# A change to a kernel

A Trainium2 kernel in raw Bass. Each change is traced through the code before it is run; then its result is given, and at the end why.

## The inputs

From the reference program:

~~~python
kernel_name = 'mk_dlrm_tower_d1_rec_r8_5889e6'
~~~

The reference program's inputs, by name, type and shape:

~~~text
dense_ctx: float32 [512, 16]
ids: int32 [512, 32]
tbl_0: float32 [1250, 64]
tbl_1: float32 [1250, 64]
tbl_2: float32 [12500, 64]
tbl_3: float32 [1250, 64]
tbl_4: float32 [12500, 64]
tbl_5: float32 [1250, 64]
tbl_6: float32 [12500, 64]
tbl_7: float32 [1250, 64]
tbl_8: float32 [1000, 64]
tbl_9: float32 [12500, 64]
tbl_10: float32 [125000, 64]
tbl_11: float32 [1250, 64]
tbl_12: float32 [1250, 64]
tbl_13: float32 [12500, 64]
tbl_14: float32 [12500, 64]
tbl_15: float32 [125000, 64]
tbl_16: float32 [1250, 64]
tbl_17: float32 [1000, 64]
tbl_18: float32 [1250, 64]
tbl_19: float32 [125000, 64]
tbl_20: float32 [1250, 64]
tbl_21: float32 [1000, 64]
tbl_22: float32 [1250, 64]
tbl_23: float32 [12500, 64]
tbl_24: float32 [1250, 64]
tbl_25: float32 [1250, 64]
tbl_26: float32 [1250, 64]
tbl_27: float32 [1250, 64]
tbl_28: float32 [1250, 64]
tbl_29: float32 [1250, 64]
tbl_30: float32 [1250, 64]
tbl_31: float32 [1250, 64]
W_top1: float32 [272, 512]
b_top1: float32 [512]
W_top2: float32 [512, 256]
b_top2: float32 [256]
W_top3: float32 [256, 1]
L0_rec_kernel: float32 [64, 496, 64]
L0_rec_W: float32 [256, 496]
L0_rec_b: float32 [256]
~~~

## The kernel

This version passes the check below.

~~~python
from contextlib import ExitStack
import concourse.bass as bass
from concourse import mybir
F32 = mybir.dt.float32
U32 = mybir.dt.uint32
I32 = mybir.dt.int32
ALU = mybir.AluOpType
ACT = mybir.ActivationFunctionType
P = 128
BATCH = 512
FIELDS = 32
EMB = 64
D1 = 256
CTX = 16
H1, H2 = 512, 256
BT = BATCH // P
CHUNKS = FIELDS // 2
SET = 4
FIRST_FIELDS = [8, 17, 21, 26, 27, 28, 29, 30]
ID_ROWS = [(0, slice(8, 18, 9)), (2, slice(21, 22)), (3, slice(26, 31))]
ONE_HOTS = len(FIRST_FIELDS) // 2
PICK = [(8, 10)] * 3 + [(10, 0)] * 5
PICK_ORDER = [(c, r, f) for c in range(ONE_HOTS) for r in range(10) for f in (2 * c, 2 * c + 1) if r < PICK[f][0]]
LAST_PICK = [max(n for n, pick in enumerate(PICK_ORDER) if pick[0] == c) for c in range(ONE_HOTS)]
FIELD = FIRST_FIELDS + [f for f in range(FIELDS) if f not in FIRST_FIELDS]
V_ROWS = 125
PER = 10
RUN = 4
OH_RING = 6
GROUP = []
for c in range(CHUNKS):
    across = [(c, False, [[(i, 2 * c), (i, 2 * c + 1)] for i in (2 * a, 2 * a + 1)]) for a in range(c)]
    within = [(c, True, [[(2 * a + 1, 2 * a), (2 * a + 2, 2 * a + 3)] for a in (c - 3, c - 1)])] if c % SET == SET - 1 else []
    at = (1 - len(GROUP)) % RUN
    GROUP += across[:at] + within + across[at:]
GROUPS = len(GROUP)
NT = 2 * GROUPS
WITHIN = [g for g in range(GROUPS) if GROUP[g][1]]
FIRST_GROUP = [min(g for g in range(GROUPS) if GROUP[g][0] == c) if c else 0 for c in range(CHUNKS)]
BLOCK, BLOCK_OF = [], []
for g, (_, within, tiles) in enumerate(GROUP):
    BLOCK_OF.append(len(BLOCK))
    if within:
        BLOCK.append(((2 * g + 1, (1, ), tiles[1][1][0]), (2 * g, (0, ), tiles[0][0][0])))
        BLOCK.append(((2 * g, (1, ), tiles[0][1][0]), (2 * g + 1, (0, ), tiles[1][0][0])))
    else:
        BLOCK.append(((2 * g, (0, 1), tiles[0][0][0]), (2 * g + 1, (0, 1), tiles[1][0][0])))
BLOCKS = len(BLOCK)
KS = 8
SLICES = BLOCKS // KS
MATRICES = [BLOCK[s * KS + k][half] for s in range(SLICES) for half in range(2) for k in range(KS)]
NM = len(MATRICES)
FIRST_CHUNK = [min(GROUP[g][0] for g in range(GROUPS) if BLOCK_OF[g] >= s * KS) for s in range(SLICES)]
COLS = 4
SLOTS = 16
WINS = -(-NT // (COLS * SLOTS))
REDUCES = NT // COLS
CTX_ROWS = 96
K_EARLY = 4
DMA_ROWS = 112
T_RING = 3
PROD_RING = RUN + 2
G_RING = 8
LEAD = 3
ROWS_RING = 4
FLIGHT = 2
REST = 320
HALF = BATCH // 2
def pair_index(i, j):
    return i * FIELDS - i * (i + 1) // 2 + (j - i - 1)
def reduced_after(g):
    return range(max(0, (g - RUN - 1) // 2), (g - 1) // 2) if g % RUN == 1 else range(0)
def plan():
    steps, chunks = [], 0
    for g in range(GROUPS):
        while chunks < CHUNKS and (chunks < max(2, ONE_HOTS) or g >= FIRST_GROUP[chunks] - min(LEAD, (chunks - 1) // 2)):
            steps.append(("fill", chunks))
            chunks += 1
        steps.append(("group", g))
    return steps
def build(nc, ids, ids_t, iota, pick, tables, kern, w_pairs, b_int, ctx_rows, w_ctx_rows, w1, b1, w2, b2, w3, ident, selector, out):
    steps = plan()
    with ExitStack() as ctx:
        def sb(name, shape, dt=F32):
            return ctx.enter_context(nc.sbuf_tensor(name, shape, dt))
        def sem(name):
            return ctx.enter_context(nc.semaphore(name))
        ids_sb = sb("ids_sb", [P, BT, FIELDS], U32)
        id_rows = sb("id_rows", [2 * ONE_HOTS, BATCH], I32)
        id_rows_f = sb("id_rows_f", [2 * ONE_HOTS, BATCH])
        ids_bc = sb("ids_bc", [V_ROWS, 2 * ONE_HOTS, BATCH])
        iota_sb = sb("iota_sb", list(iota.shape))
        gathered = sb("gathered", [P, G_RING, BT, 2 * EMB])
        x_sb = sb("x_sb", [P, CHUNKS, BATCH])
        own_sb = sb("own_sb", [P, SET // 2, BATCH])
        k_sb = sb("k_sb", [P, BLOCKS, P])
        spare = k_sb[0:V_ROWS, BLOCKS // 2:].rearrange("p g m -> p (g m)")
        one_hot = spare[:, 0:OH_RING * BATCH].rearrange("p (r n) -> p r n", n=BATCH)
        table_sb = spare[:, OH_RING * BATCH:OH_RING * BATCH + 2 * ONE_HOTS * PER * EMB].rearrange(
            "p (f r e) -> p f r e", r=PER, e=EMB)
        prod = sb("prod", [P, PROD_RING, 2, BATCH])
        pair_sums = sb("pair_sums", [P, WINS, BATCH])
        ident_sb = sb("ident_sb", [P, P])
        sel_sb = sb("sel_sb", [P, 2 * 32 - 2])
        w_pairs_sb = sb("w_pairs_sb", [P, WINS, D1])
        ctx_sb = sb("ctx_sb", [P, BATCH])
        w_ctx_sb = sb("w_ctx_sb", [P, H1])
        w1_sb = sb("w1_sb", [P, D1 // P, H1])
        w2_sb = sb("w2_sb", [P, H1 // P, H2])
        w3_sb = sb("w3_sb", [P, H2 // P])
        w3_wide = sb("w3_wide", [P, H2 // P, 32])
        b_int_sb = sb("b_int_sb", [P, D1 // P])
        b1_sb = sb("b1_sb", [P, H1 // P])
        b2_sb = sb("b2_sb", [P, H2 // P])
        y_sb = sb("y_sb", [P, P])
        rest_sb = sb("rest_sb", [P, REST])
        z_sb = own_sb[:, 0:2]
        h1_sb = prod[:, 0:2].rearrange("p a b n -> p (a b) n")
        h2_sb = prod[:, 2]
        t_ps = ctx.enter_context(nc.psum_tensor("t_ps", [P, T_RING, 2, BATCH], F32))
        tp_ps = ctx.enter_context(nc.psum_tensor("tp_ps", [P, BATCH], F32))
        sum_ps = ctx.enter_context(nc.psum_tensor("sum_ps", [P, BATCH], F32))
        ids_ps = [t_ps[0:V_ROWS, f // 2 % T_RING, f % 2, :] for f in range(2 * ONE_HOTS)]
        z_ps = [tp_ps[:], t_ps[:, (GROUPS - 3) % T_RING, 1, :]]
        y_ps = t_ps[:, (GROUPS - 3) % T_RING, 0, 0:P]
        h1_ps = [t_ps[:, g % T_RING, h, :] for g in (GROUPS - 2, GROUPS - 1) for h in range(2)]
        h2_ps = [[bank[:, 0:HALF] for bank in banks] for banks in ((sum_ps, tp_ps), h1_ps[0:2])]
        ids_in = sem("ids_in")
        iota_in = sem("iota_in")
        id_rows_in = sem("id_rows_in")
        id_rows_ready = sem("id_rows_ready")
        ids_spread = sem("ids_spread")
        ids_kept = sem("ids_kept")
        sel_in = sem("sel_in")
        picks_in = [sem(f"picks_in{f}") for f in range(2 * ONE_HOTS)]
        ident_in = sem("ident_in")
        late_in = sem("late_in")
        w3_cleared = sem("w3_cleared")
        w3_ready = sem("w3_ready")
        k_in = [sem(f"k_in{s}") for s in range(SLICES)]
        rows_in = [sem(f"rows_in{r}") for r in range(ROWS_RING)]
        one_hot_ready = sem("one_hot_ready")
        one_hot_used = sem("one_hot_used")
        filled = sem("filled")
        x_ready = sem("x_ready")
        t_ready = sem("t_ready")
        prod_ready = sem("prod_ready")
        prod_used = sem("prod_used")
        window_kept = sem("window_kept")
        z_done = sem("z_done")
        z_kept_a = sem("z_kept_a")
        z_kept_v = sem("z_kept_v")
        h1_done = sem("h1_done")
        h1_kept_a = sem("h1_kept_a")
        h1_kept_v = sem("h1_kept_v")
        h2_done = sem("h2_done")
        h2_kept_a = sem("h2_kept_a")
        h2_kept_v = sem("h2_kept_v")
        y_done = sem("y_done")
        rested = sem("rested")
        y_kept = sem("y_kept")
        stored = sem("stored")
        block = ctx.enter_context(nc.Block())
        LATE = [(w_pairs_sb[:], w_pairs), (w1_sb[:], w1[0:D1].rearrange("(k p) n -> p k n", p=P)),
                (w2_sb[:], w2.rearrange("(k p) n -> p k n", p=P)), (ctx_sb[0:CTX_ROWS], ctx_rows),
                (ctx_sb[CTX_ROWS:CTX_ROWS + CTX], ctx_rows[0:CTX]), (w_ctx_sb[0:CTX_ROWS], w_ctx_rows),
                (w_ctx_sb[CTX_ROWS:CTX_ROWS + CTX], w_ctx_rows[0:CTX]),
                (w3_sb[:], w3), (b_int_sb[:], b_int), (b1_sb[:], b1), (b2_sb[:], b2)]
        n_late = 16 * len(LATE)
        @block.sync
        def _(sp):
            sp.dma_start(ids_sb[:], ids.bitcast(U32).rearrange("(t p) f -> p t f", p=P)).then_inc(ids_in, 16)
            sp.dma_start(ident_sb[:], ident).then_inc(ident_in, 16)
            for f, field in enumerate(FIRST_FIELDS):
                if f == 4:
                    sp.wait_ge(one_hot_ready, OH_RING)
                per = PICK[f][0]
                table = tables[field].rearrange("(p r) e -> p (r e)", r=per)
                for rows in (slice(0, DMA_ROWS), slice(DMA_ROWS, V_ROWS)):
                    sp.dma_start(table_sb[rows, f, 0:per].rearrange("p r e -> p (r e)"), table[rows]).then_inc(picks_in[f], 16)
            sp.dma_start(sel_sb[:], selector).then_inc(sel_in, 16)
            for s in range(SLICES):
                if s == 1:
                    sp.wait_ge(filled, 1)
                if s == 2:
                    sp.wait_ge(filled, ONE_HOTS)
                if s >= K_EARLY:
                    sp.wait_ge(filled, max(ONE_HOTS, FIRST_CHUNK[s] - 3))
                if FIRST_CHUNK[s] >= 9 and FIRST_CHUNK[s - 1] < 9:
                    for dst, src in LATE:
                        sp.dma_start(dst, src).then_inc(late_in, 16)
                for half in range(2):
                    n = (2 * s + half) * KS * P
                    sp.dma_start(k_sb[half * EMB:(half + 1) * EMB, KS * s:KS * (s + 1), :].rearrange("p g m -> p (g m)"),
                                 kern[:, n:n + KS * P]).then_inc(k_in[s], 16)
            sp.wait_ge(y_kept, 1)
            sp.dma_start(out.rearrange("(t n) a -> t (n a)", t=BT), y_sb[::32, :]).then_inc(stored, 16)
            sp.wait_ge(stored, 16)
        @block.gpsimd
        def _(pool):
            pool.memset(w3_wide[:], 0.0).then_inc(w3_cleared, 1)
            pool.wait_ge(ids_in, 16)
            for n in range(CHUNKS - ONE_HOTS):
                if n >= G_RING:
                    pool.wait_ge(filled, n - G_RING + ONE_HOTS + 1)
                for f in range(2):
                    field = FIELD[2 * (n + ONE_HOTS) + f]
                    for t in range(BT):
                        k = (2 * n + f) * BT + t
                        landed = k - FLIGHT
                        if landed >= 0:
                            pool.wait_ge(rows_in[landed % ROWS_RING], 16 * (landed // ROWS_RING + 1))
                        pool.indirect_dma_start(
                            gathered[:, n % G_RING, t, f * EMB:(f + 1) * EMB], None, tables[field],
                            bass.IndirectOffsetOnAxis(ap=ids_sb[:, t, field:field + 1], axis=0),
                        ).then_inc(rows_in[k % ROWS_RING], 16)
                        if k:
                            pool.wait_ge(rested, k)
                        pool.memset(rest_sb[:], 0.0).then_inc(rested, 1)
        @block.tensor
        def _(pe):
            def spread_ids():
                pe.wait_ge(ident_in, 16)
                pe.wait_ge(id_rows_ready, 1)
                for f in range(2 * ONE_HOTS):
                    if f >= 2 * T_RING:
                        pe.wait_ge(ids_kept, f - 2 * T_RING + 1)
                    pe.matmul(ids_ps[f], ident_sb[0:2 * ONE_HOTS, f:f + 1].broadcast_to([2 * ONE_HOTS, V_ROWS]), id_rows_f[:],
                              start=True, stop=True).then_inc(ids_spread, 1)
            def pick_rows(c):
                if c:
                    pe.wait_ge(x_ready, 2 * c)
                for n, (chunk, r, f) in enumerate(PICK_ORDER):
                    if chunk == c:
                        if r == 0:
                            pe.wait_ge(picks_in[f], 32)
                        pe.wait_ge(one_hot_ready, n + 1)
                        half = f % 2 * EMB
                        mm = pe.matmul(tp_ps[half:half + EMB, :], table_sb[:, f, r, :], one_hot[:, n % OH_RING, :],
                                       start=(r == 0), stop=(r == PICK[f][0] - 1))
                        mm.then_inc(filled if n == LAST_PICK[c] else one_hot_used, 1)
            def turn(c):
                n = c - ONE_HOTS
                pe.wait_ge(x_ready, 2 * c)
                for rows in rows_in:
                    pe.wait_ge(rows, 16 * (n + 1) * 2 * BT // ROWS_RING)
                for t in range(BT):
                    mm = pe.transpose(tp_ps[:, t * P:(t + 1) * P], gathered[:, n % G_RING, t], ident_sb[:])
                mm.then_inc(filled, 1)
            def products(g):
                c, within, tiles = GROUP[g]
                k = BLOCK_OF[g]
                for s in range(SLICES):
                    if k <= s * KS < k + 1 + within:
                        pe.wait_ge(k_in[s], 32)
                if g >= T_RING:
                    pe.wait_ge(prod_ready, g - T_RING + 1)
                if g == 0:
                    pe.wait_ge(ids_kept, 2 * ONE_HOTS)
                if g == FIRST_GROUP[c]:
                    pe.wait_ge(x_ready, 2 * (c + 1))
                t = t_ps[:, g % T_RING]
                low, high = slice(0, EMB), slice(EMB, P)
                if not within:
                    a = tiles[0][0][0] // 2
                    pe.matmul(t[:, 0, :], k_sb[low, k, :], x_sb[low, a, :], start=True, stop=True)
                    pe.matmul(t[:, 1, :], k_sb[high, k, :], x_sb[high, a, :], start=True, stop=True).then_inc(t_ready, 1)
                    return
                a = c - SET + 1
                pe.matmul(t[low, 0, :], k_sb[high, k, low], x_sb[high, a, :], start=True, stop=True)
                pe.matmul(t[high, 1, :], k_sb[low, k, high], x_sb[low, a + 3, :], start=True, stop=True)
                for q in reduced_after(g):
                    reduce(q)
                pe.matmul(t[low, 1, :], k_sb[high, k + 1, low], x_sb[high, a + 2, :], start=True, stop=True)
                pe.matmul(t[high, 0, :], k_sb[low, k + 1, high], x_sb[low, a + 1, :], start=True,
                          stop=True).then_inc(t_ready, 1)
            def reduce(q):
                w, k = q // SLOTS, q % SLOTS
                if q == 0:
                    pe.wait_ge(sel_in, 16)
                pe.wait_ge(prod_ready, 2 * q + 2)
                if k == 0 and w >= 1:
                    pe.wait_ge(window_kept, w)
                for j in range(COLS):
                    t = COLS * q + j
                    mm = pe.matmul(sum_ps[32 * j:32 * j + 32, :], sel_sb[:, 30 - 2 * k:62 - 2 * k],
                                   prod[:, (t // 2) % PROD_RING, t % 2, :], start=(k == 0),
                                   stop=(k == SLOTS - 1 or q == REDUCES - 1), tile_position=(0, 32 * j))
                mm.then_inc(prod_used, 1)
            def z_of(m, wins):
                for w in wins:
                    mm = pe.matmul(z_ps[m], w_pairs_sb[:, w, m * P:(m + 1) * P], pair_sums[:, w, :],
                                   start=(w == 0), stop=(w == WINS - 1))
                return mm
            spread_ids()
            for kind, n in steps:
                if kind == "fill":
                    if n < ONE_HOTS:
                        pick_rows(n)
                    else:
                        turn(n)
                else:
                    products(n)
                    for q in reduced_after(n) if n not in WITHIN else ():
                        reduce(q)
            pe.wait_ge(late_in, n_late)
            pe.wait_ge(window_kept, WINS - 1)
            z_of(0, range(WINS - 1))
            pe.wait_ge(prod_ready, GROUPS - 2)
            z_of(1, range(WINS - 1))
            for q in range(REDUCES - RUN // 2, REDUCES):
                reduce(q)
            for n in range(H1 // P):
                rows = slice(32 * n, 32 * n + CTX)
                pe.matmul(h1_ps[n], w_ctx_sb[rows, n * P:(n + 1) * P], ctx_sb[rows, :], start=True, stop=False)
            pe.wait_ge(window_kept, WINS)
            for m in range(2):
                z_of(m, [WINS - 1]).then_inc(z_done, 1)
            for m in range(2):
                pe.wait_ge((z_kept_a, z_kept_v)[m], 1)
                for n in range(H1 // P):
                    mm = pe.matmul(h1_ps[n], w1_sb[:, m, n * P:(n + 1) * P], z_sb[:, m, :], start=False, stop=(m == 1))
                    if m == 1:
                        mm.then_inc(h1_done, 1)
            for half in range(2):
                part = slice(half * HALF, (half + 1) * HALF)
                for m in range(H1 // P):
                    if half == 0:
                        pe.wait_ge((h1_kept_a, h1_kept_v)[m % 2], m // 2 + 1)
                    for n in range(H2 // P):
                        mm = pe.matmul(h2_ps[half][n], w2_sb[:, m, n * P:(n + 1) * P], h1_sb[:, m, part],
                                       start=(m == 0), stop=(m == H1 // P - 1))
                        if m == H1 // P - 1:
                            mm.then_inc(h2_done, 1)
            pe.wait_ge(w3_ready, 1)
            for half in range(2):
                pe.wait_ge(h2_kept_a, half + 1)
                pe.wait_ge(h2_kept_v, half + 1)
                for m in range(H2 // P):
                    for t in (2 * half, 2 * half + 1):
                        mm = pe.matmul(y_ps[32 * t:32 * t + 32, :], w3_wide[:, m, :], h2_sb[:, m, t * P:(t + 1) * P],
                                       start=(m == 0), stop=(m == H2 // P - 1), tile_position=(0, 32 * t))
            mm.then_inc(y_done, 1)
        @block.scalar
        def _(act):
            for f, rows in ID_ROWS:
                here = ids_t[rows]
                act.dma_start(id_rows[f:f + here.shape[0], :], here).then_inc(id_rows_in, 16)
            for rows in (slice(0, DMA_ROWS), slice(DMA_ROWS, V_ROWS)):
                act.dma_start(iota_sb[rows], iota[rows]).then_inc(iota_in, 16)
            for f in range(2 * ONE_HOTS):
                act.wait_ge(ids_spread, f + 1)
                act.copy(ids_bc[:, f, :], ids_ps[f]).then_inc(ids_kept, 1)
            def keep_window(w):
                act.wait_ge(prod_used, min(SLOTS * (w + 1), REDUCES))
                act.copy(pair_sums[:, w, :], sum_ps[:]).then_inc(window_kept, 1)
            for kind, n in steps:
                if kind == "fill":
                    act.wait_ge(filled, n + 1)
                    act.copy(x_sb[:, n, :], tp_ps[:]).then_inc(x_ready, 1)
                    rows = slice(n % 2 * EMB, (n % 2 + 1) * EMB)
                    if n >= SET and n % SET == 0:
                        act.wait_ge(prod_ready, WITHIN[n // SET - 1] + 1)
                    act.copy(own_sb[rows, n % SET // 2, :], tp_ps[rows, :]).then_inc(x_ready, 1)
                else:
                    for q in reduced_after(n):
                        if q % SLOTS == SLOTS - 1:
                            keep_window(q // SLOTS)
            keep_window(WINS - 1)
            act.wait_ge(late_in, n_late)
            act.wait_ge(w3_cleared, 1)
            act.copy(w3_wide[:, :, 0:1], w3_sb[:].rearrange("p (m a) -> p m a", a=1)).then_inc(w3_ready, 1)
            act.wait_ge(z_done, 1)
            act.activation(z_sb[:, 0, :], z_ps[0], ACT.Identity, bias=b_int_sb[:, 0:1]).then_inc(z_kept_a, 1)
            for m in (0, 2):
                act.wait_ge(h1_done, m + 1)
                act.activation(h1_sb[:, m, :], h1_ps[m], ACT.Relu, bias=b1_sb[:, m:m + 1]).then_inc(h1_kept_a, 1)
            for half in range(2):
                part = slice(half * HALF, (half + 1) * HALF)
                act.wait_ge(h2_done, 2 * half + 1)
                act.activation(h2_sb[:, 0, part], h2_ps[half][0], ACT.Relu, bias=b2_sb[:, 0:1]).then_inc(h2_kept_a, 1)
            act.wait_ge(y_done, 1)
            act.copy(y_sb[:], y_ps).then_inc(y_kept, 1)
        @block.vector
        def _(dve):
            dve.wait_ge(id_rows_in, 16 * len(ID_ROWS))
            dve.tensor_copy(id_rows_f[:], id_rows[:]).then_inc(id_rows_ready, 1)
            dve.wait_ge(iota_in, 32)
            for n, (c, r, f) in enumerate(PICK_ORDER):
                if r == 0:
                    dve.wait_ge(ids_kept, f + 1)
                if n >= OH_RING:
                    last = n - OH_RING
                    chunks = len([k for k in LAST_PICK if k <= last])
                    if last in LAST_PICK:
                        dve.wait_ge(filled, chunks)
                    else:
                        dve.wait_ge(one_hot_used, last + 1 - chunks)
                dve.tensor_scalar(one_hot[:, n % OH_RING, :], ids_bc[:, f, :],
                                  iota_sb[:, PICK[f][1] + r:PICK[f][1] + r + 1], None, ALU.is_equal).then_inc(one_hot_ready, 1)
            for g in range(GROUPS):
                c, within, _ = GROUP[g]
                dve.wait_ge(t_ready, g + 1)
                if g >= PROD_RING:
                    dve.wait_ge(prod_used, (g - PROD_RING) // 2 + 1)
                if within:
                    dve.wait_ge(x_ready, 2 * (c + 1))
                    q = own_sb[:]
                else:
                    dve.wait_ge(x_ready, 2 * c + 1)
                    q = x_sb[:, c:c + 1, :].broadcast_to([P, 2, BATCH])
                dve.tensor_tensor(prod[:, g % PROD_RING], t_ps[:, g % T_RING], q, ALU.mult).then_inc(prod_ready, 1)
            dve.wait_ge(late_in, n_late)
            dve.wait_ge(z_done, 2)
            dve.tensor_scalar(z_sb[:, 1, :], z_ps[1], b_int_sb[:, 1:2], None, ALU.add).then_inc(z_kept_v, 1)
            for m in (1, 3):
                dve.wait_ge(h1_done, m + 1)
                dve.tensor_scalar(h1_sb[:, m, :], h1_ps[m], b1_sb[:, m:m + 1], 0.0, ALU.add, ALU.max).then_inc(h1_kept_v, 1)
            for half in range(2):
                part = slice(half * HALF, (half + 1) * HALF)
                dve.wait_ge(h2_done, 2 * half + 2)
                dve.tensor_scalar(h2_sb[:, 1, part], h2_ps[half][1], b2_sb[:, 1:2], 0.0, ALU.add, ALU.max).then_inc(h2_kept_v, 1)
def kernel(**inputs):
    import numpy as np
    import concourse.bacc as bacc
    from concourse.bass_utils import run_bass_kernel_spmd
    kern = np.asarray(inputs["L0_rec_kernel"])
    w = np.asarray(inputs["L0_rec_W"])
    matrices = np.zeros((EMB, NM, 2, EMB), kern.dtype)
    for m, (t, halves, i) in enumerate(MATRICES):
        for h in halves:
            _, j = GROUP[t // 2][2][t % 2][h]
            a, b = FIELD[i], FIELD[j]
            pair = pair_index(min(a, b), max(a, b))
            matrices[:, m, h, :] = kern[:, pair, :].T if a < b else kern[:, pair, :]
    w_pairs = np.zeros((P, WINS, D1), w.dtype)
    for t in range(NT):
        for h in range(2):
            a, b = sorted(FIELD[i] for i in GROUP[t // 2][2][t % 2][h])
            q, k = t // COLS, t // COLS % SLOTS
            w_pairs[32 * (t % COLS) + 2 * k + h, q // SLOTS, :] = w[:, pair_index(a, b)]
    def three_times(rows):
        out = np.zeros((CTX_ROWS, rows.shape[1]), rows.dtype)
        for k in range(3):
            out[32 * k:32 * k + CTX] = rows
        return out
    selector = np.zeros((P, 62), np.float32)
    selector[0:EMB, 30] = 1
    selector[EMB:P, 31] = 1
    row_numbers = [np.arange(V_ROWS)[:, None] * per + np.arange(per) for per in (10, 8)]
    pick = np.zeros((P, 3 * EMB), np.float32)
    pick[np.arange(P), EMB + np.arange(P) % EMB] = 1
    arrays = {
        "ids_t": np.asarray(inputs["ids"]).T,
        "iota": np.concatenate(row_numbers, axis=1).astype(np.float32),
        "pick": pick,
        "ids": np.asarray(inputs["ids"]),
        **{f"tbl_{f}": np.asarray(inputs[f"tbl_{f}"]) for f in range(FIELDS)},
        "kern": matrices.reshape(EMB, NM * P),
        "w_pairs": w_pairs,
        "b_int": np.asarray(inputs["L0_rec_b"]).reshape(-1, P).T,
        "ctx_rows": three_times(np.asarray(inputs["dense_ctx"]).T),
        "w_ctx_rows": three_times(np.asarray(inputs["W_top1"])[D1:]),
        "w1": np.asarray(inputs["W_top1"]),
        "b1": np.asarray(inputs["b_top1"]).reshape(-1, P).T,
        "w2": np.asarray(inputs["W_top2"]),
        "b2": np.asarray(inputs["b_top2"]).reshape(-1, P).T,
        "w3": np.asarray(inputs["W_top3"]).reshape(-1, P).T,
        "ident": np.eye(P, dtype=np.float32),
        "selector": selector,
    }
    nc = bacc.Bacc("TRN2", target_bir_lowering=False, num_devices=1)
    arrays = {f"in_{name}": np.ascontiguousarray(a) for name, a in arrays.items()}
    aps = {name[3:]: nc.dram_tensor(name, a.shape, mybir.dt.from_np(a.dtype), kind="ExternalInput").ap()
           for name, a in arrays.items()}
    tables = [aps.pop(f"tbl_{f}") for f in range(FIELDS)]
    out = nc.dram_tensor("out_y", (BATCH, 1), F32, kind="ExternalOutput").ap()
    build(nc, tables=tables, out=out, **aps)
    return run_bass_kernel_spmd(nc, [arrays], core_ids=[0]).results[0]["out_y"]
~~~

## The check

Each version is built for the chip and then run in the instruction-level simulator with its race detector on. The run must end, and the outputs must be finite and agree with the reference within bounds. A version can fail by a data race, a semaphore race, a deadlock, NaN or inf, wrong values, a read of memory that it has not written, or a refusal by the build. The simulator fills memory that was never written with NaN and refuses most reads of bytes that still belong to an earlier tile.

## Change 1, to the kernel above

~~~diff
--- before.py
+++ after.py
@@ -4,6 +4,7 @@
 F32 = mybir.dt.float32
 U32 = mybir.dt.uint32
 I32 = mybir.dt.int32
+F16 = mybir.dt.float16
 ALU = mybir.AluOpType
 ACT = mybir.ActivationFunctionType
 P = 128
@@ -65,6 +66,8 @@
 ROWS_RING = 4
 FLIGHT = 2
 REST = 320
+LATE_LARGE = 3
+WARM = 2
 HALF = BATCH // 2
 def pair_index(i, j):
     return i * FIELDS - i * (i + 1) // 2 + (j - i - 1)
@@ -87,7 +90,8 @@
             return ctx.enter_context(nc.semaphore(name))
         ids_sb = sb("ids_sb", [P, BT, FIELDS], U32)
         id_rows = sb("id_rows", [2 * ONE_HOTS, BATCH], I32)
-        id_rows_f = sb("id_rows_f", [2 * ONE_HOTS, BATCH])
+        id_rows_h = sb("id_rows_h", [2 * ONE_HOTS, BATCH], F16)
+        ident_h = sb("ident_h", [2 * ONE_HOTS, 2 * ONE_HOTS], F16)
         ids_bc = sb("ids_bc", [V_ROWS, 2 * ONE_HOTS, BATCH])
         iota_sb = sb("iota_sb", list(iota.shape))
         gathered = sb("gathered", [P, G_RING, BT, 2 * EMB])
@@ -114,6 +118,7 @@
         b2_sb = sb("b2_sb", [P, H2 // P])
         y_sb = sb("y_sb", [P, P])
         rest_sb = sb("rest_sb", [P, REST])
+        zeros = sb("zeros", [P, BATCH])
         z_sb = own_sb[:, 0:2]
         h1_sb = prod[:, 0:2].rearrange("p a b n -> p (a b) n")
         h2_sb = prod[:, 2]
@@ -129,6 +134,8 @@
         iota_in = sem("iota_in")
         id_rows_in = sem("id_rows_in")
         id_rows_ready = sem("id_rows_ready")
+        ident_ready = sem("ident_ready")
+        zeros_ready = sem("zeros_ready")
         ids_spread = sem("ids_spread")
         ids_kept = sem("ids_kept")
         sel_in = sem("sel_in")
@@ -186,13 +193,13 @@
                     sp.wait_ge(filled, ONE_HOTS)
                 if s >= K_EARLY:
                     sp.wait_ge(filled, max(ONE_HOTS, FIRST_CHUNK[s] - 3))
-                if FIRST_CHUNK[s] >= 9 and FIRST_CHUNK[s - 1] < 9:
-                    for dst, src in LATE:
-                        sp.dma_start(dst, src).then_inc(late_in, 16)
                 for half in range(2):
                     n = (2 * s + half) * KS * P
                     sp.dma_start(k_sb[half * EMB:(half + 1) * EMB, KS * s:KS * (s + 1), :].rearrange("p g m -> p (g m)"),
                                  kern[:, n:n + KS * P]).then_inc(k_in[s], 16)
+                late = s - (SLICES - LATE_LARGE - 1)
+                for dst, src in LATE[late:late + 1 if late < LATE_LARGE else None] if late >= 0 else ():
+                    sp.dma_start(dst, src).then_inc(late_in, 16)
             sp.wait_ge(y_kept, 1)
             sp.dma_start(out.rearrange("(t n) a -> t (n a)", t=BT), y_sb[::32, :]).then_inc(stored, 16)
             sp.wait_ge(stored, 16)
@@ -219,13 +226,17 @@
                         pool.memset(rest_sb[:], 0.0).then_inc(rested, 1)
         @block.tensor
         def _(pe):
+            def warm_up():
+                pe.wait_ge(zeros_ready, 1)
+                for _ in range(WARM):
+                    pe.matmul(sum_ps[:], zeros[:, 0:P], zeros[:], start=True, stop=True)
             def spread_ids():
-                pe.wait_ge(ident_in, 16)
+                pe.wait_ge(ident_ready, 1)
                 pe.wait_ge(id_rows_ready, 1)
                 for f in range(2 * ONE_HOTS):
                     if f >= 2 * T_RING:
                         pe.wait_ge(ids_kept, f - 2 * T_RING + 1)
-                    pe.matmul(ids_ps[f], ident_sb[0:2 * ONE_HOTS, f:f + 1].broadcast_to([2 * ONE_HOTS, V_ROWS]), id_rows_f[:],
+                    pe.matmul(ids_ps[f], ident_h[:, f:f + 1].broadcast_to([2 * ONE_HOTS, V_ROWS]), id_rows_h[:],
                               start=True, stop=True).then_inc(ids_spread, 1)
             def pick_rows(c):
                 if c:
@@ -241,6 +252,8 @@
                         mm.then_inc(filled if n == LAST_PICK[c] else one_hot_used, 1)
             def turn(c):
                 n = c - ONE_HOTS
+                if n == 0:
+                    pe.wait_ge(ident_in, 16)
                 pe.wait_ge(x_ready, 2 * c)
                 for rows in rows_in:
                     pe.wait_ge(rows, 16 * (n + 1) * 2 * BT // ROWS_RING)
@@ -292,6 +305,7 @@
                     mm = pe.matmul(z_ps[m], w_pairs_sb[:, w, m * P:(m + 1) * P], pair_sums[:, w, :],
                                    start=(w == 0), stop=(w == WINS - 1))
                 return mm
+            warm_up()
             spread_ids()
             for kind, n in steps:
                 if kind == "fill":
@@ -383,8 +397,11 @@
             act.copy(y_sb[:], y_ps).then_inc(y_kept, 1)
         @block.vector
         def _(dve):
+            dve.memset(zeros[:], 0.0).then_inc(zeros_ready, 1)
             dve.wait_ge(id_rows_in, 16 * len(ID_ROWS))
-            dve.tensor_copy(id_rows_f[:], id_rows[:]).then_inc(id_rows_ready, 1)
+            dve.tensor_copy(id_rows_h[:], id_rows[:]).then_inc(id_rows_ready, 1)
+            dve.wait_ge(ident_in, 16)
+            dve.tensor_copy(ident_h[:], ident_sb[0:2 * ONE_HOTS, 0:2 * ONE_HOTS]).then_inc(ident_ready, 1)
             dve.wait_ge(iota_in, 32)
             for n, (c, r, f) in enumerate(PICK_ORDER):
                 if r == 0:
~~~

### Trace

1. The diff, hunk by hunk.
 - An `F16` alias, plus `LATE_LARGE = 3` and `WARM = 2`.
 - `id_rows_f` (fp32 [8,512]) becomes `id_rows_h` (fp16). `ident_h` (fp16 [8,8]) is new.
 - `zeros` (fp32 [128,512]) is new.
 - Semaphores `ident_ready` and `zeros_ready` are new.
 - The `LATE` loads move: all eleven before one slice become some after each of the last slices.
 - TensorE: `warm_up` writes `sum_ps`. `spread_ids` waits on `ident_ready` and reads `ident_h` and `id_rows_h`.
 - `turn` gains a wait on `ident_in` at `n == 0`. `warm_up()` is called first.
 - VectorE: a memset of `zeros`, a cast to `id_rows_h`, a wait on `ident_in`, a cast to `ident_h`.

2. Constants. Across groups number 0+1+...+15 = 120 and within groups 4, so GROUPS = 124 and NT = 248. BLOCKS = 120 + 8 = 128, SLICES = 16, WINS = 4, REDUCES = 62 and ONE_HOTS = 4.

3. Does fp16 keep the ids exact? Field tables are viewed by `"(p r) e -> p (r e)"` with 125 partitions and 8 or 10 rows each, so ids stay below 1000 or 1250. fp16 has an 11-bit significand and holds every integer to 2048. The int32 to fp16 cast passes through VectorE's fp32, exact below 2^24. In `spread_ids` each output is 1.0 times one id plus seven products of zero, accumulated in fp32 PSUM, so the value in `ids_ps[f]` is the exact integer. The comparison `ALU.is_equal` against fp32 `iota_sb` therefore sees the same numbers as before.

4. Is the fp16 matmul legal? Both operands are fp16. The stationary is `ident_h[:, f:f + 1].broadcast_to([8, 125])` on partitions 0–7, the moving [8,512] on partitions 0–7, and the output is 125 partitions of one fp32 bank. The TensorE write to PSUM remains fp32, and 512 columns fit the 2 KiB bank. Fast weight load applies at 128 weights according to the Trainium skill on TensorE; here there are 125. The step of 0 lies inside its permitted range in any case.

5. Who writes the new operands before the read? `id_rows_h` is written by `dve.tensor_copy(id_rows_h[:], id_rows[:]).then_inc(id_rows_ready, 1)`, after `id_rows_in` reaches 48. The three ID_ROWS loads cover rows 0–1, 2 and 3–7, all 8. `ident_h` is written in full after `dve.wait_ge(ident_in, 16)` and signals `ident_ready`. TensorE waits for both values of 1 before the first read. Each semaphore has one increment on the producing instruction. A weight load may be pulled ahead of in-flight matmuls, but every byte it needs precedes the `pe.wait_ge` lines in front of the group. Neither buffer is written again.

6. The removed wait: `pe.wait_ge(ident_in, 16)` left `spread_ids`, while `turn` still reads `ident_sb` in fp32. Its first call is `turn(4)`, where n = 4 − 4 = 0, and the new branch waits for 16 there. Later turns follow it on the same sequencer. `ident_in` gets one DMA of 16, so two engines waiting on it see only the full value. No stale identity can be read.

7. Does the DVE prologue make a cycle? VectorE order is memset, wait `id_rows_in`, cast, wait `ident_in`, cast, wait `iota_in`, then the one-hots.
 - `ident_in` comes from SP's second DMA, issued before SP's first wait (`one_hot_ready`, 6, at f == 4).
 - `id_rows_in` and `iota_in` come from ScalarE DMAs issued before its first `ids_spread` wait.
 - TensorE waits `zeros_ready`, then `ident_ready`, then `id_rows_ready`; all come from that unblocked prefix.
 - For f = 6 and 7 TensorE waits `ids_kept` 1 and 2, which ScalarE raises after spreads 0 and 1.

 The chain runs forward only.

8. `warm_up`. VectorE writes all of `zeros`; the memset raises `zeros_ready`; TensorE then runs two matmuls with a 128-column stationary and 512-column moving operand, all zeros and finite. They overwrite `sum_ps`, bank of its own: `t_ps` takes 6 banks, `tp_ps` 1, `sum_ps` 1, eight in all.
 - Could the leftovers or bits corrupt the first reduction? At q = 0, k = 0, and each of the four column tiles issues `start=(k == 0)`, clearing its own 32-partition quadrant and overwriting it.
 - Could another engine be in that bank? ScalarE's first read is `keep_window(0)` after `prod_used` reaches 16, raised by reductions 0–15, issued after the warm-up. The Trainium skill on PSUM says matmuls start and complete in program order, so writes land in issue order. Row tiles do not differ either: both forms contract over 128 partitions.
 - `h2_ps` uses `sum_ps` only at the end, after `window_kept` 4.

9. The late loads. `late = s - 12`.
 - s = 0 to 11: late is negative, so the empty tuple.
 - s = 12: `LATE[0:1]`, w_pairs. s = 13: `LATE[1:2]`, w1. s = 14: `LATE[2:3]`, w2.
 - s = 15: late = 3, so `LATE[3:None]`, the remaining eight.

 That is 11 DMAs and 176 increments, equal to `n_late = 16 * len(LATE)`. The consumers (TensorE before `z_of`, ScalarE before `w3_wide`, VectorE before the z add) all wait for 176, so partial counts cannot mislead them.

10. Can SP be stuck before s = 15? Its waits in the slice loop are on `filled` at most max(4, FIRST_CHUNK[15] − 3), at most 12. Fills are raised by TensorE, which first waits on `late_in` only after the whole step loop. No loop forms. The destinations are private buffers; none aliases `k_sb`, so leaving the old position loses no protection, and the removed lines carried no wait.

11. The one-hot alias in `k_sb[..., 64:]` still ends at `filled` 4: the `s >= K_EARLY` wait is kept, and the k loads keep their semaphores `k_in[s]`, 32 each. Untouched.

12. Space, bytes per partition. Large buffers: 16384 `ids_bc` + 16384 `gathered` + 32768 `x_sb` + 4096 `own_sb` + 65536 `k_sb` + 24576 `prod` + 8192 `pair_sums` = 167936. The smaller ones before the change add to 23912, total 191848. The change gives −1024 + 16 + 2048, so 192888, some 20 KB below about 208 KiB.

13. Weighing. No fault was found. The riskiest new access is the warm-up write into `sum_ps`, closed by `start=(k == 0)` on the first reduction and by in-order matmul completion. The second risk, fp16 ids, is closed by ids below 1250. The forecast is that the version runs to the end with matching values.

Verdict before the run: it passes the check (chance of passing: 93 in 100).

### Result

The version passed the check.

## Why change 1 passed

A near version failed with a data race:

~~~text
RaceCondition: Single-core race (core 0)
WRITE(w_pairs_sb) without proper synchronization with prior op WRITE(w_pairs_sb) that updates late_in to 16, but this WRITE only waited on late_in >= 0. Both are SDMA packets (numbered per (queue, engine) ring, over the whole run, in the order their producers registered them): prior is packets on HWDGE queue of SP (qSPDynamicHW) engines 0,1,2,3,4,5,6,7,8,9,10,11,12,13,14,15 (#23 on engine 0); current is packets on HWDGE queue of SP (qSPDynamicHW) engines 0,1,2,3,4,5,6,7,8,9,10,11,12,13,14,15 (#26 on engine 0): same ring (engine 0), but no packet from #23 up to (not including) #26 carries DMB o [cut]
[cut]
~~~

From that version to this one:

~~~diff
--- before.py
+++ after.py
@@ -199,5 +199,5 @@
                                  kern[:, n:n + KS * P]).then_inc(k_in[s], 16)
                 late = s - (SLICES - LATE_LARGE - 1)
-                for dst, src in LATE[max(late, 0):late + 1 if late < LATE_LARGE else len(LATE)]:
+                for dst, src in LATE[late:late + 1 if late < LATE_LARGE else None] if late >= 0 else ():
                     sp.dma_start(dst, src).then_inc(late_in, 16)
             sp.wait_ge(y_kept, 1)
~~~

The place most open to breakage is the slice of `LATE` inside SP's loop over the 16 slices. With `late = s - (SLICES - LATE_LARGE - 1)`, `late` is −12 at s = 0, −1 at s = 11 and 0 to 3 at s = 12 to 15. The tail `if late >= 0 else ()` keeps the first twelve trips empty; the last four issue 1, 1, 1 and 8 loads, so each of the eleven destinations is written once and `late_in` ends at 176 = `n_late`.

The near version clamps only the start, `max(late, 0)`, and leaves the end `late + 1` negative. Python counts a negative end from the back of the eleven entries: s = 1 gives `LATE[0:-10]`, which is `w_pairs` alone, and s = 2 gives `LATE[0:-9]`, `w_pairs` again with `w1`. That matches the message: a second WRITE of `w_pairs_sb` against a prior one that takes `late_in` to 16, with `late_in >= 0` as its only wait on that semaphore.

The deciding rule is Python's slice rule, from the code, together with the message and the DMA page: DMAs on the same queue are not ordered in completion, so two writes of the same bytes need a semaphore wait between them.

The fp16 ids (below 1250) and the warm-up, overwritten by `start=(k == 0)`, are sound by the code.

On a chip. No chip run of this version is shown, and a pass in the simulator leaves that open.

The trace in hindsight. The forecast was right. Step 9 decided it: it ran `late` through the negative trips, closed them with the empty tuple, and counted 1 + 1 + 1 + 8 = 11 loads and 176 increments against `n_late`. That is exactly the count the near version breaks, with 1 to 10 extra loads at s = 1 to 10. Recounted against the code, the 124 groups, 128 blocks, 16 slices, 62 reductions and 192888 bytes per partition all hold. Step 13 named the `sum_ps` warm-up as the riskiest access; the near run shows the late slice was the place that broke. The pass settles, for the simulator only, the doubts about `zeros`, `ident_h` and the moved `ident_in` wait.

To carry over. When a one-time list of loads is spread over loop trips by a slice computed from the trip number, run the early trips where the bound is negative: a clamped start with an unclamped negative end reissues entries, and nothing orders the repeated DMA writes.
